# A change to a kernel

A Trainium2 kernel in raw Bass. Each change is traced through the code before it is run; then its result is given, and at the end why.

## The kernel

This version passes the check below. Parts that the changes do not touch are left out, as marked.

~~~python
from contextlib import ExitStack
import numpy as np
from concourse import mybir
F32 = mybir.dt.float32
F32R = mybir.dt.float32r
I32 = mybir.dt.int32
U32 = mybir.dt.uint32
ALU = mybir.AluOpType
ACT = mybir.ActivationFunctionType
AX_X = mybir.AxisListType.X
P = 128
EPS = 1e-5
# ... lines 13 to 87 left out
f_end_stats a_scores.6 a_scores.7 l_dstats.0 l_dstats.1 l_astats.0 a_o.0 l_astats.1 a_o.1
# ... lines 89 to 92 left out
a_m.0 a_m.1 a_k.0 a_null f_turn.0 f_turn.1 a_k.1 f_ce.0 f_ce.1 f_sw.0 a_t.0 a_kr.0 a_m.2 f_sw.1 f_me.0 a_k.2 f_ceT
f_sw.2 f_relu.0 f_relu.1 a_k.3 f_sw.3 f_ce2 a_t.1 a_kr.1 a_m.3 a_kt a_v.0 f_ce2T l_turn2 f_ml.0 f_ml.1 a_t.2 f_me.1
f_ml.2 f_ml.3 a_v.1 a_t.3 f_out.0 a_v.2 f_out.1 l_turn3 f_out.2 a_v.3 l_route a_scores.0 l_g.0 f_out.3 a_nT
a_scores.1 l_g.1 l_u.0 a_mix.0 a_scores.2 l_u.1 l_cT a_mix.1 a_scores.3 l_g.2 l_c.0 a_mix.2 a_scores.4 l_u.2 l_c.1
l_g.3 a_mix.3 a_scores.5 l_u.3 l_c.2 a_mix.4 a_scores.6 l_c.3 l_g.4 l_u.4 a_mix.5 a_scores.7 a_mix.6 l_down.0
l_down.1 l_down.2 l_down.3 a_mix.7 a_out.0 a_out.1 l_x.0 l_x.1
""",
    "DVE": """
f_stats.0 f_stats.1 a_ss.0 f_apply.0 f_apply.1 a_null a_ss.1 f_turn.0 f_turn.1 a_u.0 f_ce f_hid.0 f_ce_apply f_route
f_hid.1 a_ss.2 a_u.1 f_hid.2 a_u.2 f_ce2 f_hid.3 f_ce2_apply a_kss f_pick a_ss.3 l_turn2 a_u.3 l_res a_nexp l_norm
l_turn3 f_out.0 l_route f_out.1 l_pick f_out.2 l_hg.0 f_out.3 a_nT l_hu.0 l_coef a_mix.0 l_hg.1 a_mix.1 l_cT
f_end_stats l_hc.0 l_hu.1 l_hg.2 a_mix.2 l_hc.1 l_hu.2 a_mix.3 l_hg.3 l_hu.3 l_hc.2 a_mix.4 a_mix.5 l_hg.4 l_hu.4
l_hc.3 f_end a_mix.6 l_dstats.0 l_dstats.1 l_end.0 a_mix.7 l_end.1 l_astats.1 l_astats.0 a_o.0 l_aapply.1 l_aapply.0
a_end.0 l_xl.0 a_o.1 l_xl.1 a_end.1
""",
    "ACT": """
a_m.0 a_m.1 a_k.0 f_turn.0 f_turn.1 a_k.1 f_sw.0 a_t.0 a_m.2 f_sw.1 f_me.0 f_ceT f_sw.2 a_k.2 f_relu.0 f_relu.1
a_k.3 f_sw.3 f_pick a_t.1 a_ks a_m.3 a_v.0 f_ce2T f_ml.0 f_ml.1 a_t.2 f_me.1 f_ml.2 f_ml.3 a_v.1 a_t.3 a_nexp a_v.2
l_turn3 a_v.3 a_scores.0 l_g.0 l_exp a_scores.1 l_g.1 a_scores.2 l_cT a_scores.3 l_g.2 a_scores.4 l_g.3 a_scores.5
a_scores.6 l_g.4 a_scores.7 l_x.0 l_x.1
""",
    "POOL": """
f_stats.1 f_stats.0 a_ss.0 f_ce a_ss.1 a_keep f_ce_apply a_ss.2 f_ce2 a_kss.0.0 a_ss.3 l_turn2 a_kss.0.1 l_res
f_bias a_kss.1.0 a_kss.1.1 a_scores.0 a_scores.1 a_scores.2 a_scores.3 a_scores.4 a_scores.5 a_scores.6 f_end_stats
a_scores.7 l_dstats.0 l_dstats.1 l_astats.1 l_astats.0 a_o.0 a_o.1
""",
}
LAST_A = {
# ... lines 121 to 144 stand in the diff
LAST_F = {
    "PE": """
f_warm.1 f_swa f_mea.1 f_mea.0 f_turn.1 f_ce.1 f_me.0 f_sw.0 f_me.1 f_ml.0 f_sw.1 f_ml.1 f_ml.2 f_ceT f_ml.3 f_sw.2
f_relu.0 f_relu.1 f_sw.3 f_ce2 f_out.0 f_out.1 f_ce2T f_out.2 f_gen.0 f_out.3 f_gen.1
""",
    "DVE": """
f_stats.1 f_apply.1 f_turn.1 f_ce f_route f_ce_apply f_hid.0 f_pick f_hid.1 f_hid.2 f_hid.3 f_ce2 f_ce2_apply
f_out.0 f_out.1 f_out.2 f_gen.0 f_zstats.0 f_out.3 f_gen.1 f_zstats.1 f_zend.0 f_zend.1
""",
    "ACT": """
f_turn.1 f_me.0 f_sw.0 f_me.1 f_ml.0 f_ml.1 f_pick f_ceT f_ml.2 f_sw.1 f_sw.2 f_relu.0 f_relu.1 f_sw.3 f_ml.3 f_ce2T
""",
    "POOL": """
f_stats.1 f_ce f_ce_apply f_bias f_ce2 f_zstats.0 f_zstats.1
# ... lines 159 to 162 left out
        self.sem, self.per = sem, per
    def at(self, g, n=None):
        return g * self.per + (self.per if n is None else n)
# ... lines 166 to 173 left out
        self.scale, self.add = (1.0 + EPS, EPS * EPS) if twice else (1.0, EPS)
# ... lines 175 to 182 left out
        self.scale, self.add = (1.0 + EPS, EPS * EPS) if twice else (1.0, EPS)
def program(nc, a, out):
    x = a["L0_attn_x"]
    B, L, D = x.shape
    SEQ = 2
    G = B // SEQ
    T = SEQ * L // P
    N = T * P
    H, DH, NULLS = 16, 64, 2
# ... lines 192 to 195 left out
    J1 = I1 // P
    E1 = a["L1_ffn_router_w"].shape[1]
# ... lines 198 to 203 left out
    U = 8
    QW = 4
    with ExitStack() as ctx:
# ... lines 207 to 212 left out
        bank = [ctx.enter_context(nc.psum_tensor(f"bank{i}", [P, 512], F32)) for i in range(8)]
# ... lines 214 to 244 left out
        w0_down = sb("w0_down", [P, J0 + 1, P])
# ... lines 246 to 250 left out
        ones = sb("ones", [P, 32])
# ... lines 252 to 263 left out
        w_ml2 = sb("w_ml2", [P, J1, P])
        b_me = sb("b_me", [P, 2])
        b_f1 = sb("b_f1", [P, 2])
        b_ml = sb("b_ml", [P, J1])
# ... lines 268 to 271 left out
        xin = sb("xin", [P, T, D])
        xn = sb("xn", [P, T, D])
        x1 = sb("x1", [P, T, D])
# ... lines 275 to 282 left out
        conv = sb("conv", [P, 4, N])
        ce_rows = sb("ce_rows", [P, T, D])
# ... lines 285 to 296 left out
        square = sb("square", [P, 4, 512])
# ... lines 298 to 302 left out
        kT = sb("kT", [P, 8, N])
# ... lines 304 to 307 left out
        den = sb("den", [P, 2 * QW])
# ... lines 309 to 319 left out
        square_flat = square[:].rearrange("p k n -> p (k n)")
# ... lines 321 to 324 left out
        def early(pr, j):
            return pr[:, 2 * j::4 - j, :]
        def late(pr, j):
            return pr[:, 2 * j + 1, :]
        k_square = [unit[:, i // 2, i % 2, :] for i in range(4)]
        k_sums = k_square[0]
        k_sumsq = k_square[1][:, 0:T * H].rearrange("p (t h) -> p t h", h=H)
        mixed_flat = mixed[:].rearrange("p t c -> p (t c)").rearrange("p (j n) -> p j n", n=N)
        hid_sw = [mixed_flat[:, j, :] for j in range(4)]
# ... lines 334 to 340 stand in the diff
        for v in (unit_flat[:, 5 * N:5 * N + 2 * PH], square_flat[:, 0:2 * PH]):
            blocks = v.rearrange("p (m i q) -> p m i q", m=2, q=P)
            late_probs.append((blocks[:, :, 4:6, :], blocks[:, :, 1:4:2, :]))
        late_sum = [hid_sw[1 + i].rearrange("p (m j q) -> p m j q", m=2, q=P) for i in range(2)]
        ce_res = x4[:]
        w_f_raw = [v[:].rearrange("p t d -> p (t d)") for v in (x4m, x4, x3)]
        outT = qT
# ... lines 348 to 480 left out
        a_nexp = signal("a_nexp", 1)
        a_sq = signal("a_sq", 2 * T)
        a_ss = signal("a_ss", 2 * T)
# ... lines 484 to 487 left out
        a_kss = signal("a_kss", 1)
# ... lines 489 to 492 left out
        a_exp = signal("a_exp", 2 * H)
        a_mask = signal("a_mask", 2 * H)
        a_late = signal("a_late", U)
        a_nT = signal("a_nT", 1)
# ... lines 497 to 501 left out
        a_pv = signal("a_pv", U)
        a_mix = signal("a_mix", 4 * U)
        a_out = signal("a_out", 2)
# ... lines 505 to 508 left out
        f_pick = signal("f_pick", 10 + 2 * T)
# ... lines 510 to 513 left out
        f_hid = signal("f_hid", 2 * J1)
        f_me = signal("f_me", 2)
        f_meg = signal("f_meg", 2)
        f_ml = signal("f_ml", J1)
        f_mlg = signal("f_mlg", J1)
        f_ce = signal("f_ce", 4)
# ... lines 520 to 523 left out
        f_relu = signal("f_relu", 2)
# ... lines 525 to 528 left out
        f_bias = signal("f_bias", 5)
        f_eb = signal("f_eb", E1 * T)
# ... lines 531 to 536 left out
        def unit_of(c):
            return divmod(c, U // SEQ)
# ... lines 539 to 543 left out
        def units_ahead(text):
            steps_ahead = [s[0] for s in table(text)]
            return steps_ahead[:steps_ahead.index("e_turn1")].count("a_mix")
# ... lines 547 to 551 left out
        def turn_bank(g, h):
            return bank[5 - h if ending(g) else 4 + h]
        def ending(g):
            return g == G - 1
        def sw_banks(g, j):
            return (bank[0], bank[1]) if ending(g) and j % 2 else (bank[4], bank[5])
        def me_bank(g, j):
            return bank[2 + j] if ending(g) else bank[7]
        def ml_bank(g, j):
# ... lines 561 to 566 stand in the diff
            return x2[:].rearrange("p t d -> p (t d)") if g == 0 else hid_relu[0]
        def xm_full(g):
            return xin[:].rearrange("p t d -> p (t d)") if ending(g) else conv[:, 2, :]
        def tanh_f(g, j):
            return (kT[:, 0, :], conv[:, 0, :])[j % 2] if ending(g) else conv[:, 1, :]
# ... lines 572 to 580 stand in the diff
            return slice(2 * h * P, 2 * h * P + 2 * P)
        def rows3(ap):
            return ap.rearrange("p (t d) -> p t d", t=T)
        POOL_TIME, POOL_IDENT = 1, 4
        POOL_SEL = POOL_IDENT + 7
# ... lines 586 to 593 left out
        def plan(name, steps):
            play(steps, table(PROLOGUE[name]), e=0, l=0)
            play(steps, table(FIRST[name]), e=2, l=1, a=0, E=1)
            for i in range(1, G - 2):
                play(steps, table(MIDDLE[name]), e=i + 2, l=i + 1, a=i, f=i - 1)
# ... lines 599 to 606 stand in the diff
            return isinstance(g, int)
        def first(g):
            return known(g) and g == 0
        xv = x.rearrange("(g s) (b p) d -> g p (s b) d", s=SEQ, p=P)
        ov = out.rearrange("(g s) (b p) d -> g p (s b) d", s=SEQ, p=P)
# ... lines 612 to 616 left out
        loads1 = [
# ... lines 618 to 622 left out
            (w0_down[:, 0:J0, :], a["L0_ffn_experts_down"].rearrange("e d h -> (e d) h").rearrange("(j p) h -> p j h", p=P)),
            (w0_down[:, J0, :], a["L0_ffn_shared_down"]),
# ... lines 625 to 662 left out
        def _(sp):
            def load_x(g):
                sp.wait_ge(n_y.steps.sem, n_y.steps.at(g - 1))
                sp.dma_start(xin[:], xv[g]).then_inc(x_loaded.sem, 16)
# ... lines 667 to 689 left out
            for h in range(2):
                sp.wait_ge(n_z.steps[h].sem, n_z.steps[h].at(0))
                sp.dma_start(ov[G - 1][:, 2 * h:2 * h + 2, :], x4[:, 2 * h:2 * h + 2, :]).then_inc(last_stored, 16)
            sp.wait_ge(stored.sem, stored.at(G - 1))
            sp.wait_ge(last_stored, 32)
        @block.gpsimd
        def _(pool):
# ... lines 697 to 780 left out
            def conv_gains(g):
                if first(g):
                    pool.wait_ge(conv_set, 1)
                for k, w in enumerate((conv_a, conv_b)):
# ... lines 785 to 787 left out
                    pool.tensor_tensor(conv[:, k, :].rearrange("p (s t) -> p s t", s=SEQ),
                                       conv[:, 2 + k, :].rearrange("p (s t) -> p s t", s=SEQ),
# ... lines 790 to 797 left out
            def norms(g, t):
                pool.wait_ge(a_ss.sem, a_ss.at(g, 2 * t + 2))
                pool.tensor_tensor(rnorm[:, 1, t, :], sumsq[:, t % 2, :], minus_half[:], ALU.pow).then_inc(a_root.sem, 1)
            def k_norms(g, b, part):
                pool.wait_ge(a_kss.sem, a_kss.at(g))
                ts = slice(2 * b, 2 * b + 2)
                hs = slice(H // 2 * part, H // 2 * (part + 1))
                pool.tensor_tensor(rnorm[:, 0, ts, hs], k_sumsq[:, ts, hs], minus_half[:, hs].unsqueeze(1).to_broadcast([P, 2, H // 2]),
                                   ALU.pow).then_inc(a_kroot.sem, 1)
            def mask(g, c):
                for s in range(2):
                    h = 2 * c + s
                    pool.wait_ge(a_exp.sem, a_exp.at(g, 2 * h + 2))
                    for step, tile in ((1, 0), (-1, 1)):
                        pd = probs[h % 4][:, tile:4:2, :]
                        pool.affine_select(out=pd, in_=pd, compare_op=ALU.is_ge, fill=0.0, base=0,
                                           pattern=[[0, 2], [step, P]], channel_multiplier=-step).then_inc(a_mask.sem, 1)
                pool.wait_ge(a_mask.sem, a_mask.at(g, 4 * c + 4))
                if c > 1:
# ... lines 817 to 826 stand in the diff
                pool.tensor_tensor(ce_res, ce_rows[:], row_g1[:].unsqueeze(1).to_broadcast([P, T, D]), ALU.mult).then_inc(f_res.sem, 1)
                pool.wait_ge(f_res.sem, f_res.at(g, 1))
# ... lines 829 to 835 stand in the diff
                terms = mix_terms(g)
                mix_bias = terms[0]
                for e in range(1, E1):
                    if e == E1 - 1:
                        pool.wait_ge(f_bias.sem, f_bias.at(g, e))
                    pool.tensor_tensor(terms[e - 1], row_out[:, e - 1, :].unsqueeze(1).to_broadcast([P, T, D]),
                                       pick1[:, 0, :, e:e + 1].to_broadcast([P, T, D]), ALU.mult).then_inc(f_bias.sem, 1)
                    if e > 1:
                        pool.wait_ge(f_bias.sem, f_bias.at(g, 2 * e - 2))
                        pool.tensor_tensor(mix_bias, mix_bias, terms[e - 1], ALU.add).then_inc(f_bias.sem, 1)
            plan("POOL", {
                "s_sel": s_sel, "s_conv": s_conv, "s_last": s_last, "s_slopes": s_slopes, "s_fill": s_fill, "s_colb": s_colb, "s_kvlo": s_kvlo, "s_null": null_pads, "s_scale": null_norms,
                "e_stats": root(n_x), "e_scan": conv_gains, "l_turn2": root(n_y), "l_res": root(n_l), "l_dstats": half_root(n_d),
                "l_astats": half_root(n_a), "a_keep": keep_x2, "a_ss": norms, "a_kss": k_norms, "a_scores": mask, "a_o": half_root(n_o),
                "f_stats": half_root(n_m), "f_ce": root(n_c), "f_ce_apply": ce_residual2, "f_ce2": root(n_c2),
                "f_bias": weigh_biases, "f_end_stats": root(n_f), "f_zstats": lambda g, h: half_root(n_z)(0, h),
            })
        @block.scalar
        def _(act):
# ... lines 855 to 858 left out
            act.dma_start(xin[:], xv[0]).then_inc(x0_loaded, 16)
            for dst, src in loads1[:BESIDE]:
                act.dma_start(dst, src).then_inc(loaded1, 16)
            def s_phase():
                act.wait_ge(loaded0, 16 * 3)
                made_by(act.activation(col["decay"], col["lnabs"], ACT.Exp))
                act.wait_ge(z_made, 1)
                made_by(act.activation(col["r"], col["nz"], ACT.Exp))
# ... lines 867 to 883 left out
            def s_w0():
# ... lines 885 to 887 left out
                act.activation(w0_down[:], w0_down[:], ACT.Copy, scale=0.5).then_inc(w0_rest, 1)
# ... lines 889 to 960 left out
            def exps0(g):
                act.wait_ge(l_pick.sem, l_pick.at(g, 2 + 2 * T))
                act.activation(exp0[:], exp0[:], ACT.Exp).then_inc(l_exp.sem, 1)
# ... lines 964 to 973 left out
            def xa_cols(g, h):
                act.wait_ge(l_xt.sem, l_xt.at(g, h + 1))
                act.activation(xaT.hi[:, half(h)], down_bank(g, h)[:, half(h)], ACT.Copy).then_inc(l_xc.sem, 1)
            def projected(g, t):
# ... lines 978 to 984 left out
                for k in range(2):
                    act.wait_ge(a_took.sem, a_took.at(g, use("m", t, k) + 1))
                    if t >= 2:
                        act.wait_ge(a_ss.sem, a_ss.at(g, 2 * (t - 2) + 1))
                    elif not first(g):
                        act.wait_ge(a_ss.sem, a_ss.at(g - 1, 2 * (t + 2) + 1))
                    act.activation(square[:, 2 * (t % 2) + k, :], unit[:, t % 2, 2 + k, :], ACT.Square).then_inc(a_sq.sem, 1)
            def flat_k(g, i):
                for k in range(2):
# ... lines 994 to 996 left out
                    act.activation(kT[:, k_pair(i, k), :], bank[n % 3][:], ACT.Copy)
# ... lines 998 to 1015 left out
            def null_exps(g):
                act.wait_ge(a_nullc.sem, a_nullc.at(g))
                if first(g):
                    act.wait_ge(pads_zeroed, 2)
                for k in range(NULLS):
                    last = act.activation(null_slots[:, :, :, :, k], null_s[:, :, :, k].rearrange("p t (q i) -> p t q i", i=QW), ACT.Exp)
# ... lines 1022 to 1027 stand in the diff
                    m = 2 * c + s
                    pr = probs[m % 4]
# ... lines 1030 to 1036 stand in the diff
                            last = act.activation(early(pr, j)[:, 1, :], k0[:, 1, :], ACT.Exp, bias=bias_k0b[:, h:h + 1], scale=by)
                        else:
                            last = act.activation(early(pr, j), k0, ACT.Exp, bias=bias_k0[:, h:h + 1], scale=by)
                    last.then_inc(a_exp.sem, 1)
                    act.wait_ge(a_s.sem, a_s.at(g, 6 * c + 6))
# ... lines 1042 to 1048 stand in the diff
                act.wait_ge(f_turned.sem, f_turned.at(g, h + 1))
                act.activation(xm_full(g)[:, half(h)], turn_bank(g, h)[:, half(h)], ACT.Copy).then_inc(f_cols.sem, 1)
                act.activation(xm.hi[:, half(h)], turn_bank(g, h)[:, half(h)], ACT.Copy).then_inc(f_high.sem, 1)
            def f_route(g):
                act.wait_ge(f_pick.sem, f_pick.at(g, 3 + 2 * T))
                act.activation(gap1[:], gap1[:], ACT.Tanh, scale=0.5).then_inc(f_gap.sem, 1)
            def f_sw(g, j):
                act.wait_ge(f_gu.sem, f_gu.at(g, j + 1))
                act.activation(tanh_f(g, j), sw_banks(g, j)[0][:], ACT.Tanh, scale=0.5).then_inc(f_tanh.sem, 1)
            def f_me_(g, j):
                act.wait_ge(f_me.sem, f_me.at(g, j + 1))
# ... lines 1060 to 1068 stand in the diff
            def f_relu_(g, j):
                act.wait_ge(f_r.sem, f_r.at(g, j + 1))
                act.activation(hid_relu[j], bank[6 + j][:], ACT.Relu, bias=b_f1[:, j:j + 1]).then_inc(f_relu.sem, 1)
            def f_ce2_apply(g):
                act.wait_ge(f_gT.sem, f_gT.at(g))
                act.activation(ce_T, bank[6][:], ACT.Copy).then_inc(f_cec.sem, 1)
            plan("ACT", {
# ... lines 1076 to 1078 left out
                "l_x": xa_cols, "a_m": projected, "a_k": flat_k, "a_ks": k_cols, "a_t": flat, "a_v": values, "a_nexp": null_exps,
                "a_scores": score_exps,
                "f_turn": f_apply, "f_pick": f_route, "f_sw": f_sw, "f_me": f_me_, "f_ml": f_ml_,
                "f_cet": f_ce_apply, "f_relu": f_relu_, "f_ce2t": f_ce2_apply,
            })
        @block.vector
        def _(dve):
# ... lines 1086 to 1221 left out
            def half_residual(norm, g, h, dst, normed, res):
                dve.wait_ge(norm.steps[h].sem, norm.steps[h].at(g, 7))
                ts = slice(2 * h, 2 * h + 2)
                V.tensor_tensor(dst[:, ts, :], normed[:, ts, :], res[:, ts, :], ALU.add).then_inc(norm.steps[h].sem, 1)
# ... lines 1226 to 1233 left out
            def e_scan(g):
# ... lines 1235 to 1241 left out
                for k in range(2):
                    dve.wait_ge(l_conv.sem, l_conv.at(g, 1 + k))
                    V.tensor_tensor_scan(conv[:, 2 + k, :], decay_row[:], conv[:, k, :], 0.0, ALU.mult, ALU.add).then_inc(l_conv.sem, 1)
            def e_sum(g):
                dve.wait_ge(l_gain.sem, l_gain.at(g))
                V.tensor_tensor(conv[:, 0, :], conv[:, 0, :], conv[:, 1, :], ALU.add).then_inc(l_conv.sem, 1)
# ... lines 1248 to 1263 left out
            def low(part, full):
                V.tensor_tensor(part.lo, full, part.hi.bitcast(F32), ALU.subtract).then_inc(l_low.sem, 1)
# ... lines 1266 to 1274 left out
            def l_route(g):
                s = l_pick
                dve.wait_ge(l_routed.sem, l_routed.at(g, 1))
                parts = bank[3][:, 0:T * 16].rearrange("p (t k e) -> p t e k", k=2, e=8)
                V.tensor_reduce(logit0[:], parts, AX_X, ALU.add).then_inc(s.sem, 1)
# ... lines 1280 to 1330 left out
            def a_null(g):
                dve.wait_ge(a_nulls.sem, a_nulls.at(g))
                parts = bank[3][:, 0:2 * T * H * NULLS].rearrange("p (t k c) -> p t c k", k=2, c=H * NULLS)
                V.tensor_reduce(null_s[:].rearrange("p t h n -> p t (h n)"), parts, AX_X, ALU.add).then_inc(a_nullc.sem, 1)
# ... lines 1335 to 1345 left out
            def a_ksums(g):
# ... lines 1347 to 1349 left out
                V.tensor_scalar(k_sumsq.rearrange("p t (c j) -> p t c j", j=4),
                                bank[3][:].rearrange("p (t c j) -> p t c j", t=T, j=32)[:, :, :, 0:4],
                                1e-24, 1.0 / 64.0, ALU.max, ALU.mult).then_inc(a_kss.sem, 1)
# ... lines 1353 to 1364 left out
            def a_nrows_(g):
                dve.wait_ge(a_nT.sem, a_nT.at(g))
# ... lines 1367 to 1370 left out
            def a_mixes(g, c):
                s = a_mix
# ... lines 1373 to 1377 left out
                blocks = slice(8 * b, 8 * b + 8)
                dve.wait_ge(s.sem, s.at(g, 4 * c + 1))
                V.tensor_tensor(den[:], den_rows[:, 0::32], null_sum[:, blocks, q], ALU.add).then_inc(a_tot.sem, 1)
                if q == 0 and b:
                    dve.wait_ge(a_nshare.sem, a_nshare.at(g, b))
                dve.wait_ge(a_tot.sem, a_tot.at(g, c + 1))
                V.reciprocal(recip[:, q, :], den[:]).then_inc(s.sem, 1)
                dve.wait_ge(s.sem, s.at(g, 4 * c + 2))
# ... lines 1386 to 1392 stand in the diff
                    parts = recip[:].rearrange("p q k -> p k q").unsqueeze(3).to_broadcast([P, 2 * QW, QW, NULLS])
                    V.tensor_tensor(share, share, parts, ALU.mult).then_inc(a_nshare.sem, 1)
                    dve.wait_ge(a_nshare.sem, a_nshare.at(g, b + 1))
                    V.transpose(null_T[:, half(b)], null_rows[:, half(b)]).then_inc(a_nn.sem, 1)
            def a_out_(g, h):
                dve.wait_ge(a_out.sem, a_out.at(g, h + 1))
                half_stats(n_o, g, h, lambda t: out_bank(g, h)[:, t * P:(t + 1) * P])
            def a_end(g, h):
# ... lines 1401 to 1405 left out
            def f_stats(g, h):
# ... lines 1407 to 1410 left out
            def f_lows(g, h):
                dve.wait_ge(f_high.sem, f_high.at(g, h + 1))
                V.tensor_tensor(xm.lo[:, half(h)], turn_bank(g, h)[:, half(h)], xm.hi[:, half(h)].bitcast(F32), ALU.subtract).then_inc(f_low.sem, 1)
            def f_ce_(g):
                for b in range(2):
                    dve.wait_ge(f_ce.sem, f_ce.at(g, b + 1))
                    V.tensor_tensor(ce_rows[:, 2 * b:2 * b + 2, :], ce_and_logits(b)[:, :, 0:P], row_ce[:].unsqueeze(1).to_broadcast([P, 2, D]), ALU.add).then_inc(f_ced.sem, 1)
                dve.wait_ge(f_ced.sem, f_ced.at(g, 2))
                stats(n_c, g, lambda t: ce_rows[:, t, :])
            def f_ce_apply(g):
                apply(n_c, g, ce_rows, lambda t: ce_rows[:, t, :])
            def f_ce2(g):
                dve.wait_ge(f_ce.sem, f_ce.at(g))
                dve.wait_ge(f_res.sem, f_res.at(g))
                V.tensor_tensor(ce_rows[:], rows3(bank[6][:]), ce_res, ALU.add).then_inc(f_ced.sem, 1)
                dve.wait_ge(f_ced.sem, f_ced.at(g, 3))
                stats(n_c2, g, lambda t: ce_rows[:, t, :])
            def f_ce2_apply(g):
                apply(n_c2, g, ce_rows, lambda t: ce_rows[:, t, :])
            def f_route(g):
                s = f_pick
                for b in range(2):
                    dve.wait_ge(f_ce.sem, f_ce.at(g, b + 1))
# ... lines 1434 to 1458 left out
            def f_sw(g, j):
# ... lines 1460 to 1465 left out
            def f_out(g, t):
                dve.wait_ge(f_e.sem, f_e.at(g, t + 1))
                if t == 0:
                    dve.wait_ge(f_bias.sem, f_bias.at(g))
                acc = mixed_out(g)[:, t, :]
                for n, e in enumerate((0, 1, 3) if ending(g) else range(E1)):
                    if n:
                        dve.wait_ge(f_eb.sem, f_eb.at(g, (3 if ending(g) else E1) * t + n))
                    V.scalar_tensor_tensor(out=acc, in0=mix_bank(g, t)[:, e * P:(e + 1) * P], scalar=pick1[:, 0, t, e:e + 1],
                                           in1=acc if n else mix_terms(g)[0][:, t, :], op0=ALU.mult, op1=ALU.add).then_inc(f_eb.sem, 1)
            def f_gen_(g, h):
                dve.wait_ge(f_gen.sem, f_gen.at(0, h + 1))
                dve.wait_ge(f_eb.sem, f_eb.at(g, 3 * (2 * h + 2)))
                for t in tiles(h):
                    V.scalar_tensor_tensor(out=x1[:, t, :], in0=gen_bank(h)[:, t * P:(t + 1) * P], scalar=pick1[:, 0, t, 2:3],
                                           in1=x1[:, t, :], op0=ALU.mult, op1=ALU.add).then_inc(f_gend.sem, 1)
# ... lines 1482 to 1488 left out
            def f_end_stats(g):
                dve.wait_ge(f_eb.sem, f_eb.at(g))
                stats(n_f, g, lambda t: x4m[:, t, :])
            def f_end(g):
# ... lines 1493 to 1508 left out
        def _(pe):
# ... lines 1510 to 1518 left out
            def turn(dst, src):
                for t in range(4):
                    last = nc.tensor.transpose(dst[:, t * P:(t + 1) * P], src(t), ident[:])
# ... lines 1522 to 1537 left out
            def s_turn():
                pe.wait_ge(loaded2, 16 * LOADS2)
                for i in range(2):
                    last = nc.tensor.transpose(bank[0][:, (i + 1) * P:(i + 2) * P], ce_raw[i], ident[:])
                for f in range(2):
                    for j in range(QW):
                        last = mm(bank[0][32 * j:32 * j + 32, 3 * P + 32 * f:3 * P + 32 * f + 32], nv_rows[:, 32 * f:32 * f + 32], ident[0:32, 0:32],
                                  start=True, stop=True)
                last.then_inc(pe_made, 1)
# ... lines 1547 to 1550 left out
                for i in range(3):
                    last = nc.tensor.transpose(bank[7][:, i * P:(i + 1) * P], me_raw[i], ident[:])
                last.then_inc(pe_made, 1)
# ... lines 1554 to 1567 left out
            def s_fold4(part):
# ... lines 1569 to 1580 left out
                else:
# ... lines 1582 to 1590 left out
                    for c in range(8):
                        last = mm(fold_cols[:, 8 + 4 * c:12 + 4 * c], wqT[:, c, :], nk_zT[:, 4 * c:4 * c + 4], start=True, stop=True)
                    last.then_inc(pe_made, 1)
            def e_turn1(g):
# ... lines 1595 to 1597 left out
                elif g >= 2:
# ... lines 1599 to 1601 left out
                    elif g >= 3:
                        pe.wait_ge(f_eb.sem, f_eb.at(g - 3))
                turn(bank[7], lambda t: xn[:, t, :]).then_inc(l_turned.sem, 1)
            def l_turn2(g):
                if known(g) and g == 1:
                    pe.wait_ge(all_set, 1)
                if g:
                    pe.wait_ge(a_kss.sem, a_kss.at(g - 1))
                pe.wait_ge(l_conv.sem, l_conv.at(g))
                turn(bank[3], lambda t: conv[:, 0, t * P:(t + 1) * P]).then_inc(l_turned.sem, 1)
            def l_turn3(g):
                pe.wait_ge(n_l.steps.sem, n_l.steps.at(g))
                turn(bank[3], lambda t: xn[:, t, :]).then_inc(l_turned.sem, 1)
            def l_route(g):
                pe.wait_ge(l_low.sem, l_low.at(g, 1))
                for t in range(T):
                    last = mm_twin(bank[3][:, 16 * t:16 * t + 16], xlT[:, t * P:(t + 1) * P], w0_router)
                last.then_inc(l_routed.sem, 1)
            def without_f(g):
                return known(g) and g < 2
            def l_cT(g):
                pe.wait_ge(l_coefd.sem, l_coefd.at(g))
                if not without_f(g):
                    pe.wait_ge(f_eb.sem, f_eb.at(g - 2, 3 * E1))
                for t in range(T):
                    last = nc.tensor.transpose(bank[6][0:E0, t * P:(t + 1) * P], pick0[:, 0, t, :], ident[:])
                last.then_inc(l_routed.sem, 1)
            def l_g_(g, j):
                if j:
                    pe.wait_ge(l_hg.sem, l_hg.at(g, j))
                elif not without_f(g):
                    pe.wait_ge(f_eb.sem, f_eb.at(g - 2, E1))
                mm3(bank[4][:], w0_gate[:, j * P:(j + 1) * P], xlT).then_inc(l_g.sem, 1)
            def l_u_(g, j):
                if j:
                    pe.wait_ge(l_hu.sem, l_hu.at(g, j))
                elif not without_f(g):
                    pe.wait_ge(f_eb.sem, f_eb.at(g - 2, 2 * E1))
# ... lines 1640 to 1646 left out
            def l_down_(g, t):
# ... lines 1648 to 1650 left out
                for j in range(J0 + 1):
                    last = mm(down_bank(g, t // 2)[:, t * P:(t + 1) * P], hid0[:, j, t * P:(t + 1) * P], w0_down[:, j, :],
                              start=(j == 0), stop=(j == J0))
                last.then_inc(l_down.sem, 1)
            def half_turn(dst, h, src):
                for t in tiles(h):
                    last = nc.tensor.transpose(dst[:, t * P:(t + 1) * P], src[:, t, :], ident[:])
                return last
            def mirror_odd(dst, ts, src):
                for t in ts:
                    last = nc.tensor.transpose(dst[:, t * P:(t + 1) * P], src(t), ident[:, ::-1] if t % 2 else ident[:])
# ... lines 1662 to 1665 left out
            def a_null(g):
# ... lines 1667 to 1672 left out
                for t in range(T):
                    last = mm_twin(bank[3][:, 64 * t:64 * t + 64], xaT[:, t * P:(t + 1) * P], w_nk)
                last.then_inc(a_nulls.sem, 1)
# ... lines 1676 to 1678 left out
            def a_m(g, t):
# ... lines 1680 to 1688 left out
            def a_k(g, i):
# ... lines 1690 to 1697 left out
            def a_kr(g, r):
# ... lines 1699 to 1701 left out
                for c in range(4):
                    last = mm(bank[3][32 * c:32 * c + 32, :], sel_k[:, r, :], k_square[c], start=(r == 0), stop=(r == 1),
                              skip_group_check=True)
                last.then_inc(a_ksum.sem, 1)
# ... lines 1706 to 1708 left out
            def a_t(g, t):
# ... lines 1710 to 1714 left out
            def a_v(g, t):
                for k in range(2):
                    n = use("v", t, k)
                    free(g, n)
                    mm3(bank[n % 3][:], xaT[:, t * P:(t + 1) * P],
                        w_kv[:, H * DH + 512 * k:H * DH + 512 * k + 512]).then_inc(a_put.sem, 1)
# ... lines 1721 to 1739 stand in the diff
                early_keys(0, 0, 0)
                early_keys(0, 0, 1)
                late_keys(1, 1, 0).then_inc(a_odd1.sem, 1)
                late_keys(1, 1, 1).then_inc(a_odd1.sem, 1)
                early_keys(1, 0, 0)
# ... lines 1745 to 1754 left out
            def a_nT_(g):
                pe.wait_ge(a_nexp.sem, a_nexp.at(g))
                if ending(g):
# ... lines 1758 to 1760 left out
                mirror_odd(bank[3], range(T), lambda t: null_p[:, t, :, :].rearrange("p i r -> p (i r)")).then_inc(a_nT.sem, 1)
            def a_mix_(g, c):
                b, q = unit_of(c)
                quad = [(slice(32 * i, 32 * i + 32), QW * q + i, probs[(2 * c + i % 2) % 4], i // 2) for i in range(QW)]
                pe.wait_ge(a_mask.sem, a_mask.at(g, 4 * c + 4))
                if c:
                    pe.wait_ge(a_tot.sem, a_tot.at(g, c))
                elif first(g):
                    pe.wait_ge(all_set, 1)
                else:
# ... lines 1771 to 1790 stand in the diff
                        mm(parts[f][rs, 0:P], val[:, 2 * b, h, fs], early(pr, j)[:, 0, :], start=True, stop=True, skip_group_check=True)
                    for rs, h, pr, j in quad:
                        mm(parts[f][rs, P:2 * P], val[:, 2 * b, h, fs], early(pr, j)[:, 1, ::-1], start=True, stop=False, skip_group_check=True)
                    for rs, h, pr, j in quad:
                        last = mm(parts[f][rs, P:2 * P], val[:, 2 * b + 1, h, fs], late(pr, j)[:, ::-1], start=False, stop=True, skip_group_check=True)
                last.then_inc(a_pv.sem, 1)
# ... lines 1797 to 1803 stand in the diff
                for t in tiles(h):
                    ts = slice(t * P, (t + 1) * P)
                    for c in range(8):
                        mm(out_bank(g, h)[:, ts], outT[:, c, ts], w_out[:, c, :], start=(c == 0), stop=False)
                    if t == 2 * h:
                        pe.wait_ge(a_nn.sem, a_nn.at(g, h + 1))
                    last = mm(out_bank(g, h)[:, ts], null_T[:, ts], w_nulls[:], start=False, stop=True)
                last.then_inc(a_out.sem, 1)
            def f_turn(g, h):
# ... lines 1813 to 1816 left out
                if not ending(g) and h == 0:
                    pe.wait_ge(l_low.sem, l_low.at(g + 1, 3))
                half_turn(turn_bank(g, h), h, x4m).then_inc(f_turned.sem, 1)
            def f_ce_(g, h):
                pe.wait_ge(f_cols.sem, f_cols.at(g, h + 1))
                if not ending(g) and h == 0:
                    pe.wait_ge(l_low.sem, l_low.at(g + 1))
                for t in tiles(h):
                    last = mm(ce_and_logits(h)[:, t % 2, :], xm_full(g)[:, t * P:(t + 1) * P], w_cr[:], start=True, stop=True)
                last.then_inc(f_ce.sem, 1)
            def f_sw(g, j):
                js = slice(j * P, (j + 1) * P)
# ... lines 1829 to 1831 left out
                elif not ending(g):
                    pe.wait_ge(f_hid.sem, f_hid.at(g, 2 * j))
                elif j >= 2:
                    pe.wait_ge(f_hid.sem, f_hid.at(g, 2 * j - 2))
# ... lines 1836 to 1848 left out
            def f_me_(g, j):
# ... lines 1850 to 1852 left out
                elif j:
                    pe.wait_ge(f_meg.sem, f_meg.at(g, 1))
                    pe.wait_ge(f_relu.sem, f_relu.at(g, 2))
                else:
                    pe.wait_ge(f_pick.sem, f_pick.at(g, 2))
                    pe.wait_ge(f_ced.sem, f_ced.at(g, 2))
                cols = half(1) if ending(g) else slice(0, N)
                mm(me_bank(g, j)[:, cols], w_me[:, js], xm_full(g)[:, cols], start=True, stop=True).then_inc(f_me.sem, 1)
            def f_ml_(g, j):
# ... lines 1862 to 1864 left out
                elif j < 2:
                    pe.wait_ge(f_hid.sem, f_hid.at(g))
                else:
                    pe.wait_ge(f_mlg.sem, f_mlg.at(g, j - 1))
                mm3(ml_bank(g, j)[:], w_ml1[:, js], xm).then_inc(f_ml.sem, 1)
            def f_ce_apply(g):
                pe.wait_ge(n_c.steps.sem, n_c.steps.at(g))
                if ending(g):
                    pe.wait_ge(f_pick.sem, f_pick.at(g, 2))
                turn(bank[6], lambda t: ce_rows[:, t, :]).then_inc(f_ce.sem, 1)
            def f_relu_(g, j):
                js = slice(j * P, (j + 1) * P)
                pe.wait_ge(f_cec.sem, f_cec.at(g, 1))
                if ending(g) and j:
                    pe.wait_ge(f_pick.sem, f_pick.at(g, 2))
                    pe.wait_ge(f_ced.sem, f_ced.at(g, 2))
                elif j:
                    pe.wait_ge(f_meg.sem, f_meg.at(g, 1))
                mm(bank[6 + j][:], w_f1[:, js], ce_T, start=True, stop=True).then_inc(f_r.sem, 1)
            def f_ce2(g):
                pe.wait_ge(f_relu.sem, f_relu.at(g))
                for t in range(T):
                    ts = slice(t * P, (t + 1) * P)
                    for j in range(2):
                        last = mm(bank[6][:, ts], hid_relu[j][:, ts], w_f2[:, j, :], start=(j == 0), stop=(j == 1))
                last.then_inc(f_ce.sem, 1)
            def f_ce2_apply(g):
                pe.wait_ge(n_c2.steps.sem, n_c2.steps.at(g))
                turn(bank[6], lambda t: ce_rows[:, t, :]).then_inc(f_gT.sem, 1)
            def f_out(g, t):
                ts = slice(t * P, (t + 1) * P)
                if t == 0:
                    pe.wait_ge(f_mlg.sem, f_mlg.at(g))
                    pe.wait_ge(f_meg.sem, f_meg.at(g))
                    if ending(g):
                        pe.wait_ge(f_hid.sem, f_hid.at(g))
                    else:
                        pe.wait_ge(f_cec.sem, f_cec.at(g))
                out_b = mix_bank(g, t)
                for j in range(J1):
                    mm(out_b[:, 0:P], hid_sw[j][:, ts], w_sw2[:, j, :], start=(j == 0), stop=(j == J1 - 1))
                for j in range(2):
                    mm(out_b[:, P:2 * P], hid_me[j][:, ts], w_c2[:, j, :], start=(j == 0), stop=(j == 1))
# ... lines 1908 to 1914 stand in the diff
                pe.wait_ge(f_mlg.sem, f_mlg.at(g))
                for t in tiles(h):
                    done = mm(gen_bank(h)[:, t * P:(t + 1) * P], ce_T[:, t * P:(t + 1) * P], w_gen[:], start=True, stop=True)
                done.then_inc(f_gen.sem, 1)
            plan("PE", {
# ... lines 1920 to 1922 left out
                "l_x": l_x, "a_null": a_null, "a_m": a_m, "a_k": a_k, "a_kr": a_kr, "a_kt": a_kt, "a_t": a_t, "a_v": a_v,
                "a_scores": a_scores, "a_nt": a_nT_, "a_mix": a_mix_, "a_out": a_out_,
                "f_turn": f_turn, "f_swa": f_sw_ahead, "f_mea": f_me_ahead, "f_ce": f_ce_, "f_sw": f_sw, "f_me": f_me_, "f_ml": f_ml_,
                "f_cet": f_ce_apply, "f_relu": f_relu_, "f_ce2": f_ce2, "f_ce2t": f_ce2_apply, "f_out": f_out, "f_gen": f_gen_,
# ... lines 1927 to 1943 left out
~~~

## The check

Each version is built for the chip and then run in the instruction-level simulator with its race detector on. The run must end, and the outputs must be finite and agree with the reference within bounds. A version can fail by a data race, a semaphore race, a deadlock, NaN or inf, wrong values, a read of memory that it has not written, or a refusal by the build. The simulator fills memory that was never written with NaN and refuses most reads of bytes that still belong to an earlier tile.

## Change 1, to the kernel above

~~~diff
--- before.py
+++ after.py
@@ -121,24 +121,24 @@
     "PE": """
 a_m.0 a_m.1 a_null a_k.0 a_k.1 f_turn.0 f_turn.1 f_ce.0 f_ce.1 f_sw.0 a_t.0 a_m.2 a_k.2 f_sw.1 a_kr.0 f_me.0 f_ceT
 f_sw.2 a_k.3 f_relu.0 f_relu.1 a_t.1 f_sw.3 a_m.3 a_v.0 a_kr.1 f_ce2 a_kt a_t.2 f_ml.0 a_v.1 f_me.1 a_t.3 f_ml.1
-f_ce2T f_ml.2 a_v.2 f_ml.3 a_v.3 f_out.0 f_out.1 a_scores.0 f_out.2 f_out.3 a_scores.1 a_nT a_mix.0 a_scores.2
-a_mix.1 a_scores.3 a_mix.2 a_scores.4 a_mix.3 a_scores.5 a_mix.4 a_scores.6 a_mix.5 a_scores.7 a_out.0 a_mix.6
-a_mix.7 a_out.1 F_turn.0 F_ce.0
+f_ce2T f_ml.2 a_v.2 f_ml.3 a_v.3 a_scores.0 a_nT f_out.0 f_out.1 a_scores.1 f_out.2 f_out.3 a_scores.2 a_mix.0
+a_scores.3 a_mix.1 a_scores.4 a_mix.2 a_scores.5 a_mix.3 a_scores.6 a_mix.4 a_scores.7 a_mix.5 a_out.0 a_mix.6 a_mix.7
+a_out.1 F_turn.0 F_ce.0
 """,
     "DVE": """
 f_stats.1 f_stats.0 a_ss.0 f_apply.0 f_apply.1 a_ss.1 f_turn.0 f_turn.1 a_u.0 f_ce f_hid.0 f_route a_null f_ce_apply
-f_hid.1 a_ss.2 a_u.1 f_hid.2 a_u.2 f_hid.3 a_ss.3 f_ce2 a_kss a_u.3 f_ce2_apply f_pick f_out.0 f_out.1 f_out.2
-a_nexp f_out.3 a_nT a_mix.0 f_end_stats a_mix.1 a_mix.2 a_mix.3 a_mix.4 a_mix.5 f_end a_o.0 a_mix.6 a_mix.7 a_end.0
+f_hid.1 a_ss.2 a_u.1 f_pick f_hid.2 a_u.2 f_hid.3 a_ss.3 f_ce2 a_kss a_u.3 f_ce2_apply a_nexp a_nT f_out.0 f_out.1
+f_out.2 f_out.3 f_end_stats a_mix.0 a_mix.1 a_mix.2 f_end a_mix.3 a_mix.4 a_mix.5 a_o.0 a_mix.6 a_mix.7 a_end.0
 F_stats.0 F_apply.0 a_o.1 F_turn.0 a_end.1
 """,
     "ACT": """
-a_m.0 a_m.1 a_k.0 f_turn.0 f_turn.1 a_k.1 f_sw.0 a_t.0 a_m.2 f_sw.1 f_me.0 f_ceT a_k.2 f_sw.2 a_k.3 a_t.1 f_relu.0
-f_relu.1 f_sw.3 a_m.3 a_ks a_v.0 a_t.2 f_ml.0 a_v.1 f_pick a_t.3 f_ml.1 f_ce2T f_ml.2 f_me.1 a_v.2 f_ml.3 a_v.3
-a_scores.0 a_nexp a_scores.1 a_scores.2 a_scores.3 a_scores.4 a_scores.5 a_scores.6 a_scores.7 F_turn.0
+a_m.0 a_m.1 a_k.0 f_turn.0 f_turn.1 a_k.1 f_sw.0 a_t.0 a_m.2 f_sw.1 f_pick f_me.0 f_ceT a_k.2 f_sw.2 a_k.3 a_t.1 f_relu.0
+f_relu.1 f_sw.3 a_m.3 a_ks a_v.0 a_t.2 f_ml.0 a_v.1 a_t.3 f_ml.1 f_ce2T f_ml.2 f_me.1 a_v.2 f_ml.3 a_v.3
+a_nexp a_scores.0 a_scores.1 a_scores.2 a_scores.3 a_scores.4 a_scores.5 a_scores.6 a_scores.7 F_turn.0
 """,
     "POOL": """
-f_stats.0 f_stats.1 a_ss.0 a_ss.1 f_ce f_ce_apply a_ss.2 a_ss.3 f_ce2 a_kss.0.0 a_kss.0.1 f_bias a_kss.1.0 a_kss.1.1
-a_scores.0 a_scores.1 a_keep f_end_stats a_scores.2 a_scores.3 a_scores.4 a_scores.5 a_scores.6 a_scores.7 a_o.0
+f_stats.0 f_stats.1 a_ss.0 a_ss.1 f_ce a_keep f_ce_apply a_ss.2 f_bias a_ss.3 f_ce2 a_kss.0.0 a_kss.0.1 a_kss.1.0 a_kss.1.1
+a_scores.0 a_scores.1 f_end_stats a_scores.2 a_scores.3 a_scores.4 a_scores.5 a_scores.6 a_scores.7 a_o.0
 F_stats.0 a_o.1
 """,
 }
@@ -334,7 +334,8 @@
         hid_me = [mixed_flat[:, 4 + j, :] for j in range(2)]
         hid_relu = [mixed_flat[:, 6 + j, :] for j in range(2)]
         null_rows, null_T = hid_relu[1], hid_sw[3]
-        hid_ml = [square[:, j, :] for j in range(4)]
+        ml_early = [square[:, j, :] for j in range(4)]
+        ml_last = [v.rearrange("p t d -> p (t d)") for v in (x1[:], xn[:], xin[:], w0_down[:, 0:4, :])]
         null_slots = null_p[:, :, :, 0:QW * NULLS].rearrange("p t i (q n) -> p t q i n", n=NULLS)
         den_rows, rec_cols = bank[7][:, 2 * P:4 * P], hid_sw[0][:, 2 * P:4 * P]
         late_probs = []
@@ -561,6 +562,8 @@
             return bank[2 + j % 2] if ending(g) else bank[4 + j % 2]
         def mix_bank(g, t):
             return bank[(4, 5, 0, 1)[t]] if ending(g) else bank[4 + t]
+        def hid_ml(g):
+            return ml_last if g == G - 2 else ml_early
         def gen_bank(h):
             return bank[2 + h]
         def tanh_l0(g):
@@ -572,9 +575,13 @@
         def mixed_out(g):
             return x1 if ending(g) else x4m
         def mix_terms(g):
+            if g >= G - 2:
+                return [rows3(conv[:, k, :]) for k in ((1, 2, 3) if ending(g) else (0, 3, 3))]
+            return (ce_rows[:], ce_res, ce_res)
+        def late_home(g, c):
             if ending(g):
-                return [conv[:, k, :].rearrange("p (t d) -> p t d", t=T) for k in (1, 2, 3)]
-            return (ce_rows[:], ce_res, ce_res)
+                return conv[:, 1 + c % 2, :].rearrange("p (m j q) -> p m j q", m=2, q=P)
+            return late_sum[c % 2]
         def tiles(h):
             return range(2 * h, 2 * h + 2)
         def half(h):
@@ -599,8 +606,8 @@
             play(steps, table(LAST_L[name]), l=G - 1, a=G - 2, f=G - 3)
             play(steps, table(LAST_A[name]), a=G - 1, f=G - 2, F=G - 1)
             play(steps, table(LAST_F[name]), f=G - 1)
-        def pv_bank(g, c):
-            return bank[4 if ending(g) and c % 2 else 3]
+        def score_banks(g, c):
+            return bank[4:7] if ending(g) and c and c % 2 == 0 else bank[0:3]
         def turn1_unit(g):
             return units_ahead(FIRST["PE"] if g == 0 else MIDDLE["PE"]) if g < G - 2 else None
         def known(g):
@@ -817,10 +824,10 @@
                     pool.wait_ge(a_den.sem, a_den.at(g, c - 1))
                 elif first(g):
                     pool.wait_ge(all_set, 1)
-                else:
+                elif not ending(g):
                     pool.wait_ge(f_e.sem, f_e.at(g - 1))
                     pool.wait_ge(a_den.sem, a_den.at(g - 1))
-                pool.tensor_tensor(late_sum[c % 2], late_probs[c % 2][0], late_probs[c % 2][1], ALU.add).then_inc(a_late.sem, 1)
+                pool.tensor_tensor(late_home(g, c), late_probs[c % 2][0], late_probs[c % 2][1], ALU.add).then_inc(a_late.sem, 1)
             def ce_residual2(g):
                 pool.wait_ge(stored.sem, stored.at(g))
                 pool.wait_ge(n_c.steps.sem, n_c.steps.at(g))
@@ -829,7 +836,7 @@
                 pool.tensor_tensor(ce_res, ce_res, row_res[:].unsqueeze(1).to_broadcast([P, T, D]), ALU.add).then_inc(f_res.sem, 1)
             def weigh_biases(g):
                 pool.wait_ge(f_coefd.sem, f_coefd.at(g))
-                if not ending(g):
+                if g < G - 2:
                     pool.wait_ge(f_gT.sem, f_gT.at(g))
                 if not (known(g) and g >= G - 2):
                     pool.wait_ge(n_l.steps.sem, n_l.steps.at(g + 2))
@@ -1022,6 +1029,9 @@
                 last.then_inc(a_nexp.sem, 1)
             def score_exps(g, c):
                 b, _ = unit_of(c)
+                home = score_banks(g, c)
+                if ending(g) and c > 1:
+                    act.wait_ge(a_pv.sem, a_pv.at(g, c - 1))
                 if c % 2 == 0:
                     act.wait_ge(a_kroot.sem, a_kroot.at(g, c // 2 + 1))
                 for s in range(2):
@@ -1030,7 +1040,7 @@
                     act.wait_ge(a_s.sem, a_s.at(g, 6 * c + (6 if s else 2)))
                     for j in range(2):
                         h = head_of(m, j)
-                        k0 = bank[s][:, 2 * P * j:2 * P * (j + 1)].rearrange("p (k q) -> p k q", k=2)
+                        k0 = home[s][:, 2 * P * j:2 * P * (j + 1)].rearrange("p (k q) -> p k q", k=2)
                         by = rnorm[:, 0, 2 * b, h:h + 1]
                         if h < STEEP:
                             act.activation(early(pr, j)[:, 0, :], k0[:, 0, :], ACT.Exp, bias=bias_k0[:, h:h + 1], scale=by)
@@ -1042,7 +1052,7 @@
                     for j in range(2):
                         h = head_of(m, j)
                         by = rnorm[:, 0, 2 * b + 1, h:h + 1]
-                        last = act.activation(late(pr, j), bank[2][:, 2 * P * s + P * j:2 * P * s + P * (j + 1)], ACT.Exp,
+                        last = act.activation(late(pr, j), home[2][:, 2 * P * s + P * j:2 * P * s + P * (j + 1)], ACT.Exp,
                                               bias=bias_k1[:, h:h + 1], scale=by)
                     last.then_inc(a_exp.sem, 1)
             def f_apply(g, h):
@@ -1060,9 +1070,9 @@
                 act.activation(hid_me[j], me_bank(g, j)[:], ACT.Gelu, bias=b_me[:, j:j + 1]).then_inc(f_meg.sem, 1)
             def f_ml_(g, j):
                 act.wait_ge(f_ml.sem, f_ml.at(g, j + 1))
-                if j == 0 and not (known(g) and g == G - 1):
+                if j == 0 and g < G - 2:
                     act.wait_ge(a_ss.sem, a_ss.at(g + 1))
-                act.activation(hid_ml[j], ml_bank(g, j)[:], ACT.Gelu, bias=b_ml[:, j:j + 1]).then_inc(f_mlg.sem, 1)
+                act.activation(hid_ml(g)[j], ml_bank(g, j)[:], ACT.Gelu, bias=b_ml[:, j:j + 1]).then_inc(f_mlg.sem, 1)
             def f_ce_apply(g):
                 act.wait_ge(f_ce.sem, f_ce.at(g, 3))
                 act.activation(ce_T, bank[6][:], ACT.Copy).then_inc(f_cec.sem, 1)
@@ -1386,7 +1396,7 @@
                 V.transpose(rec_cols.rearrange("p (n i) -> p n i", i=32), recip[:, q, :].unsqueeze(2).to_broadcast([P, 2 * QW, 32])).then_inc(s.sem, 1)
                 dve.wait_ge(s.sem, s.at(g, 4 * c + 3))
                 dve.wait_ge(a_pv.sem, a_pv.at(g, c + 1))
-                V.tensor_tensor(outT[:, 2 * q:2 * q + 2, half(b)], pv_bank(g, c)[:].rearrange("p (f n) -> p f n", f=2),
+                V.tensor_tensor(outT[:, 2 * q:2 * q + 2, half(b)], bank[3][:].rearrange("p (f n) -> p f n", f=2),
                                 rec_cols.unsqueeze(1).to_broadcast([P, 2, 2 * P]), ALU.mult).then_inc(s.sem, 1)
                 if q == U // SEQ - 1:
                     share = null_rows.rearrange("p (k r) -> p k r", r=32)[:, blocks, 0:QW * NULLS].rearrange("p k (q n) -> p k q n", n=NULLS)
@@ -1721,19 +1731,25 @@
             def a_scores(g, c):
                 if c == 0:
                     pe.wait_ge(a_took.sem, a_took.at(g))
+                elif not ending(g) or c == 1:
+                    pe.wait_ge(a_exp.sem, a_exp.at(g, 4 * c))
+                elif c == 2:
+                    pe.wait_ge(f_eb.sem, f_eb.at(g - 1, 3 * E1))
                 else:
-                    pe.wait_ge(a_exp.sem, a_exp.at(g, 4 * c))
+                    pe.wait_ge(a_exp.sem, a_exp.at(g, 4 * c - 4))
                 seq = seq_of(2 * c)
+                home = score_banks(g, c)
+                unseen = 0 if ending(g) and c == 2 else 64
                 def part(i):
                     return 2 * (c % 4) + i, seq
                 def early_keys(s, i, k):
-                    rs, cs, (p, b), n = slice(64 * s, 64 * s + 64), slice(64 * k, 64 * k + 64), part(i), 2 * P - 64 * k
-                    return mm(bank[s][cs, 2 * P * (i + 1) - n:2 * P * (i + 1)], kT[rs, p, 2 * P * b + 64 * k:2 * P * b + 64 * k + 64],
+                    rs, cs, (p, b), n = slice(64 * s, 64 * s + 64), slice(64 * k, 64 * k + 64), part(i), 2 * P - unseen * k
+                    return mm(home[s][cs, 2 * P * (i + 1) - n:2 * P * (i + 1)], kT[rs, p, 2 * P * b + 64 * k:2 * P * b + 64 * k + 64],
                               qT[rs, p, 2 * P * (b + 1) - n:2 * P * (b + 1)], start=True, stop=True)
                 def late_keys(s, i, k):
-                    rs, cs, (p, b), n = slice(64 * s, 64 * s + 64), slice(64 * k, 64 * k + 64), part(i), 64 * k + 64
+                    rs, cs, (p, b), n = slice(64 * s, 64 * s + 64), slice(64 * k, 64 * k + 64), part(i), P - unseen * (1 - k)
                     tile1 = 2 * P * b + P
-                    return mm(bank[2][cs, 2 * P * s + P * i:2 * P * s + P * i + n], kT[rs, p, tile1 + 64 * k:tile1 + 64 * k + 64],
+                    return mm(home[2][cs, 2 * P * s + P * i:2 * P * s + P * i + n], kT[rs, p, tile1 + 64 * k:tile1 + 64 * k + 64],
                               qT[rs, p, tile1:tile1 + n], start=True, stop=True)
                 late_keys(1, 0, 1)
                 late_keys(1, 0, 0)
@@ -1771,20 +1787,18 @@
                     pe.wait_ge(f_eb.sem, f_eb.at(g - 1))
                 if c == turn1_unit(g):
                     pe.wait_ge(l_conv.sem, l_conv.at(g + 2, 2))
-                if ending(g) and c > 1:
-                    pe.wait_ge(a_mix.sem, a_mix.at(g, 4 * c - 4))
-                elif c and not ending(g):
-                    pe.wait_ge(a_mix.sem, a_mix.at(g, 4 * c))
                 den = bank[7][:, 0:2 * P]
-                parts = [pv_bank(g, c)[:, 2 * P * f:2 * P * (f + 1)] for f in range(2)]
+                parts = [bank[3][:, 2 * P * f:2 * P * (f + 1)] for f in range(2)]
                 for rs, h, pr, j in quad:
                     mm(den[rs, 0:P], ones[:], early(pr, j)[:, 0, :], start=True, stop=True, skip_group_check=True)
                 pe.wait_ge(a_late.sem, a_late.at(g, c + 1))
                 for i, (rs, h, pr, j) in enumerate(quad):
-                    last = mm(den[rs, P:2 * P], ones[:], late_sum[c % 2][:, i % 2, j, ::-1], start=True, stop=True, skip_group_check=True)
+                    last = mm(den[rs, P:2 * P], ones[:], late_home(g, c)[:, i % 2, j, ::-1], start=True, stop=True, skip_group_check=True)
                 last.then_inc(a_den.sem, 1)
                 if c == 0:
                     pe.wait_ge(a_nrows.sem, a_nrows.at(g, 1))
+                else:
+                    pe.wait_ge(a_mix.sem, a_mix.at(g, 4 * c))
                 for f in range(2):
                     fs = slice(32 * f, 32 * f + 32)
                     for rs, h, pr, j in quad:
@@ -1797,7 +1811,9 @@
             def a_out_(g, h):
                 if h == 0:
                     pe.wait_ge(a_mix.sem, a_mix.at(g, 4 * (U // 2)))
-                    if not ending(g):
+                    if ending(g):
+                        pe.wait_ge(a_exp.sem, a_exp.at(g, 4 * U - 4))
+                    else:
                         pe.wait_ge(l_hu.sem, l_hu.at(g + 1))
                 else:
                     pe.wait_ge(a_mix.sem, a_mix.at(g))
@@ -1908,7 +1924,7 @@
                 if not ending(g):
                     mm(out_b[:, 2 * P:3 * P], ce_T[:, ts], w_gen[:], start=True, stop=True)
                 for j in range(J1):
-                    done = mm(out_b[:, 3 * P:], hid_ml[j][:, ts], w_ml2[:, j, :], start=(j == 0), stop=(j == J1 - 1))
+                    done = mm(out_b[:, 3 * P:], hid_ml(g)[j][:, ts], w_ml2[:, j, :], start=(j == 0), stop=(j == J1 - 1))
                 done.then_inc(f_e.sem, 1)
             def f_gen_(g, h):
                 pe.wait_ge(f_cec.sem, f_cec.at(g))
~~~

### Trace

1. Hunks in order.
- LAST_A tables: PE runs `a_scores.0 a_nT` before `f_out`, with scores two units ahead of `a_mix`. DVE moves `f_pick`, `a_nexp`, `a_nT` earlier. ACT moves `f_pick` and `a_nexp`. POOL moves `a_keep` and `f_bias`.
- `hid_ml(g)`: for G-2 it is x1, xn, xin, w0_down[0:4]; otherwise square.
- `mix_terms`: G-2 uses conv 0,3,3. `late_home`: G-1 uses conv 1 and 2.
- `score_banks`: G-1, even c≥2, uses banks 4..6. `pv_bank` goes; bank 3 always.
- Pool mask c=0 and c=1 drop their f_e/a_den waits when ending; `weigh_biases` drops f_gT for G-2.
- ACT exps gain an a_pv wait; ACT f_ml drops a_ss for G-2.
- PE a_scores has new waits and `unseen`; a_mix moves its wait on DVE; a_out gains a_exp.

2. Shapes. E1=4 (four P-wide blocks per 512 bank), T=4, U=8. Each new ml home is [P,4,128] flattened to 512. `l_g.0..4` gives J0+1=5 slots in w0_down, so `0:4` fits. `late_home` splits 512 as 2·2·128, like `late_sum`. All are SBUF, so Pool operands are legal.

3. Are x1, xn, xin, w0_down dead when ACT writes them for G-2? In MIDDLE, e=i+2 and l=i+1 rewrite x1, xn, xin while a=i and f=i-1 run, so the usual A and F code cannot keep data there. LAST_A has no e or l step. PE `f_ml` waits `f_hid.at(g)` for j<2, and DVE reaches `f_hid.3` after all LAST_L work, so DVE readers are finished. PE readers (`l_turn3`, `l_down`) precede on PE, whose matmuls complete in program order (the Trainium skill, TensorE page). Later users: `xm_full(G-1)`=xin is written after `f_turned(G-1)`, after `f_out` on PE; x1 is written by f_out(G-1). Closed on the printed lines; some special ending homes are left out.

4. Was the removed a_ss wait still needed? It protected square against DVE's sums of squares. G-2 no longer writes square. G-1 still does, but it skipped this wait already through `g == G - 1`, and attention is over by then.

5. conv 0 and 3 for G-2's bias. Pool runs f_bias after f_coefd(G-2). That follows PE f_ce(G-2), which is after PE `l_turn2(G-1)` read conv 0. conv 3 was read by Pool's `conv_gains`, whose `l_gain` DVE's `e_sum` waited for before the f_coefd that Pool waits for. Counts: e=1 gives 1; e=2 gives 2, wait 2, add 3; e=3 waits 3, gives 4, wait 4, add 5. `signal("f_bias", 5)` agrees. DVE f_out reads conv 0 after `f_bias.at(g)`. The next writer of conv 0 is `tanh_f(G-1,1)`, behind F_turn, which needs a_end, later on DVE than f_out. The f_gT wait guarded ce_rows and ce_res, no longer the targets.

6. Does `late_home` c=0 (conv 1) collide with `tanh_f(G-2)`=conv 1? Pool waits a_exp; ACT's exps wait a_s; PE a_scores.0 follows f_ml.0, which waited all f_hid, the tanh readers. c=1 (conv 2) overwrites `xm_full(G-2)`: PE's f_ce and f_me.1 reads precede a_scores.1 on PE. Dropping the f_e(g-1) wait is therefore sound, since hid_sw[1..2] are untouched. `mix_terms(G-1)` conv 1..3 are written after f_coefd(G-1), behind F_turn on PE, after a_mix.7.

7. Score banks and waits. c=1 waits a_exp 4 (unit 0, banks 0..2). c=2 waits `f_eb.at(g - 1, 3 * E1)`=12, so banks 4,5,6 of f_out tiles 0..2 are consumed; f_out.3 is in bank 7. c=3 waits 8 (unit 1 read). c=4 waits 12 (unit 2 read banks 4..6). c=7 waits 24 (unit 5). Each matches the last user of its bank triple.

8. Stale columns. The usual code writes 2P-64k early and 64k+64 late, leaving masked columns from older contents. For c=2 `unseen` is 0: early 256 and 256, late 128 and 128. These stay inside each half and read q within its block, so units 4 and 6 find finite scores there. Normal late width P-64(1-k) equals the old 64k+64.

9. Probs reuse. Unit c overwrites `probs[m % 4]` of unit c-2. Formerly PE order placed a_mix.(c-2) before a_scores.c; now a_scores.2 precedes a_mix.0. The new `a_pv.at(g, c - 1)` at c=2 waits 1, the end of a_mix.0, which itself waited a_mask and a_late. At c=7 it waits 6, unit 5 finished. Covered.

10. PV bank 3 and bank 7. For c>0, PV waits `a_mix.at(g, 4 * c)`, so DVE has read unit c-1. For c=0 it waits a_nrows. Denominator matmuls now run before that wait, for every group; `a_tot.at(g,c)` shows den_rows in bank 7 was read, and DVE's later steps for that unit read SBUF and bank 3. For c=0 the f_eb(g-1) wait frees bank 7 from f_out.3.

11. a_nT earlier: is bank 3 free of `a_ksums`? Formerly a_scores.1 implied it through a_kroot. Now PE has passed f_ce2T, which waits n_c2; DVE applies that in `f_ce2_apply`, after `a_kss`. DVE then writes null_rows=hid_relu[1], whose PE reader f_ce2 precedes. rec_cols and null_T lie in hid_sw, which f_out reads; DVE writes them only after a_den or a_pv of PE units behind f_out.3. The ending branch's body in a_nT_ is left out.

12. Deadlock in early part. DVE f_pick needs ACT's gap after f_sw.1; ACT f_pick needs DVE f_route, before it. PE f_sw.1 needs f_hid.0, earlier. Pool f_bias needs DVE f_pick, which precedes a_ss.3 and f_ce2 on DVE; f_pick needs no later Pool step. Leaving the f_gT wait would have looped; it is gone. `a_keep` between f_ce and f_ce_apply repeats the order of the preceding table; its body is left out.

13. Deadlock in the score part. ACT unit 2 needs a_mix.0; a_mix.0 needs mask 0 and a_nrows, both available. PE a_scores.3 needs only exp unit 1. a_scores.4 needs exp unit 2, behind a_mix.0. a_scores.5 needs unit 3, behind a_mix.1. a_scores.7 needs unit 5, behind a_mix.3, already issued. Pool mask 2 needs a_den 1. Pool f_end_stats needs DVE f_end_stats, which needs only f_out. DVE a_o.0 follows a_mix.5, as PE a_out.0 does. No cycle.

14. a_out.0 waits a_exp 28: units 0..6 done, unit 6 behind a_mix.4. Unit 7 may still be reading banks 0..2. `out_bank` is left out, but the old code ran a_out.0 after a_scores.7 with no exp wait, so its half 0 was outside 0..2. The new wait frees 4..6. a_out.1 waits all a_mix. F_turn.0 in bank 5 comes later still.

15. Weighing: every moved buffer gains a wait or a chain that orders it. The riskiest access is the probs overwrite two units ahead, closed by `act.wait_ge(a_pv.sem, a_pv.at(g, c - 1))`; next is ml_last, whose hidden users cannot all be seen. The forecast is a pass.

Verdict before the run: it passes the check (chance of passing: 82 in 100).

### Result

The version passed the check. It also gave the right result on a Trainium2 chip.

## Why change 1 passed

A near version failed with a data race:

~~~text
RaceCondition: Single-core race (core 0)
WRITE(square) without proper synchronization with prior op READ(square) which is PE instruction #5458, but this WRITE is only synchronized with PE instructions through #5443.
Prior Instruction I-14602 :  PE Matmult out=[dt.float32@bank6_set+384:[[512, 128], [1, 128]]] in=[dt.float32@w_ml2_set:[[512, 128], [1, 128]], dt.float32@square_set+256:[[2048, 128], [1, 128]]] start_tensor_calc=True stop_tensor_calc=False tile_size=(128, 128) tile_position=(0, 0) 
[cut]
~~~

From that version to this one (the hunks that bear on the fault; one other is left out):

~~~diff
--- before.py
+++ after.py
@@ -335,5 +335,6 @@
         hid_relu = [mixed_flat[:, 6 + j, :] for j in range(2)]
         null_rows, null_T = hid_relu[1], hid_sw[3]
-        hid_ml = [square[:, j, :] for j in range(4)]
+        ml_early = [square[:, j, :] for j in range(4)]
+        ml_last = [v.rearrange("p t d -> p (t d)") for v in (x1[:], xn[:], xin[:], w0_down[:, 0:4, :])]
         null_slots = null_p[:, :, :, 0:QW * NULLS].rearrange("p t i (q n) -> p t q i n", n=NULLS)
         den_rows, rec_cols = bank[7][:, 2 * P:4 * P], hid_sw[0][:, 2 * P:4 * P]
@@ -562,4 +563,6 @@
         def mix_bank(g, t):
             return bank[(4, 5, 0, 1)[t]] if ending(g) else bank[4 + t]
+        def hid_ml(g):
+            return ml_last if g == G - 2 else ml_early
         def gen_bank(h):
             return bank[2 + h]
@@ -1068,7 +1071,7 @@
             def f_ml_(g, j):
                 act.wait_ge(f_ml.sem, f_ml.at(g, j + 1))
-                if j == 0 and not (known(g) and g == G - 1):
+                if j == 0 and g < G - 2:
                     act.wait_ge(a_ss.sem, a_ss.at(g + 1))
-                act.activation(hid_ml[j], ml_bank(g, j)[:], ACT.Gelu, bias=b_ml[:, j:j + 1]).then_inc(f_mlg.sem, 1)
+                act.activation(hid_ml(g)[j], ml_bank(g, j)[:], ACT.Gelu, bias=b_ml[:, j:j + 1]).then_inc(f_mlg.sem, 1)
             def f_ce_apply(g):
                 act.wait_ge(f_ce.sem, f_ce.at(g, 3))
@@ -1921,5 +1925,5 @@
                     mm(out_b[:, 2 * P:3 * P], ce_T[:, ts], w_gen[:], start=True, stop=True)
                 for j in range(J1):
-                    done = mm(out_b[:, 3 * P:], hid_ml[j][:, ts], w_ml2[:, j, :], start=(j == 0), stop=(j == J1 - 1))
+                    done = mm(out_b[:, 3 * P:], hid_ml(g)[j][:, ts], w_ml2[:, j, :], start=(j == 0), stop=(j == J1 - 1))
                 done.then_inc(f_e.sem, 1)
             def f_gen_(g, h):
~~~

The weakest place is `square`. `late_probs[1]` is built on `square_flat[:, 0:2 * PH]`, so odd score units likely keep their probabilities there, and `hid_ml` kept the FFN's hidden values in the same buffer.

In the earlier PE list `f_out.3` stood before `a_scores.1`. ACT's exps of unit 1 wait on `a_s`, so PE's program-order completion put every `f_out` read before them. The new list has `a_scores.1 f_out.2 f_out.3`, so that wait no longer covers tiles 2 and 3.

The near version shows this. Its unprotected READ is a matmul of `w_ml2` with `square_set+256` into `bank6_set+384`. That is `f_out` tile 2 (`bank[4 + t]`, columns `3 * P:`), and the writer is synchronized only through PE #5443, short of #5458. The message does not name the writer; ACT's exp of unit 1 is likely.

The line that repairs it is `return ml_last if g == G - 2 else ml_early`, with ACT writing and PE reading through `hid_ml(g)`. The new homes x1, xn, xin and part of w0_down have finished their printed earlier uses. The rule comes from the code and message; in-order matmul completion is from the Trainium skill's TensorE page.

The trace in hindsight. The forecast was right, but the trace never found the main hazard. Step 3 showed the new homes dead and step 4 noted "G-2 no longer writes square", without asking who would write `square` while `f_out.2` and `f_out.3` still read it, had the hidden values stayed there. Step 9 checked only reuse of probs between units, not the first odd fill. Step 15 therefore did not weigh that access.

The recounts hold: f_eb 12, a_exp 8, 12, 24 and 28, a_pv 1 and 6, f_bias 5.

Steps 3, 11, 12 and 14 rest partly on left-out lines (ending homes, the body of `a_nT_`, `a_keep`, `out_bank`); the pass settles those doubts for this run. Step 8's need for `unseen` is not run on its own.

To carry over. When a schedule change moves one stage's score matmuls ahead of another stage's last readers, list every view laid over each scratch buffer, and check that the first write through one view waits for the last read through the other.
